# A change to a kernel

A Trainium2 kernel in raw Bass. Each change is traced through the code before it is run; then its result is given, and at the end why.

## The inputs

The reference program's inputs, by name, type and shape:

~~~text
L0_attn_x: float32 [16, 256, 128]
L0_attn_in_proj_w: float32 [512, 128]
L0_attn_conv_w: float32 [256, 1, 4]
L0_attn_conv_b: float32 [256]
L0_attn_x_proj_w: float32 [96, 256]
L0_attn_dt_proj_w: float32 [256, 64]
L0_attn_dt_proj_b: float32 [256]
L0_attn_A_log: float32 [256, 16]
L0_attn_D: float32 [256]
L0_attn_out_proj_w: float32 [128, 256]
L0_ffn_gate_w: float32 [8, 128]
L0_ffn_w1: float32 [8, 128, 512]
L0_ffn_b1: float32 [8, 512]
L0_ffn_w2: float32 [8, 512, 128]
L0_ffn_b2: float32 [8, 128]
L1_attn_w_qkv: float32 [384, 128]
L1_attn_b_qkv: float32 [384]
L1_attn_w_out: float32 [128, 128]
L1_attn_b_out: float32 [128]
L1_ffn_wqkv: float32 [2, 128, 1536]
L1_ffn_q_scale: float32 [2, 64]
L1_ffn_k_scale: float32 [2, 64]
L1_ffn_wo: float32 [2, 512, 128]
L1_ffn_ln_g: float32 [2, 128]
L1_ffn_ln_b: float32 [2, 128]
L1_ffn_w1: float32 [2, 128, 682]
L1_ffn_b1: float32 [2, 682]
L1_ffn_w2: float32 [2, 341, 128]
L1_ffn_b2: float32 [2, 128]
~~~

## The kernel

This version passes the check below. Parts that the changes do not touch are left out, as marked.

~~~python
import numpy as np
import concourse.bass as bass
from concourse import mybir
from contextlib import ExitStack
F32, BF16, I32, U32 = mybir.dt.float32, mybir.dt.bfloat16, mybir.dt.int32, mybir.dt.uint32
ALU = mybir.AluOpType
ACT = mybir.ActivationFunctionType
AX = mybir.AxisListType
P = 128
SEQS, L, DM = 16, 256, 128
NPAIR = SEQS // 2
T = 2 * L
TT = T // P
DI, NS, DC, DR = 256, 16, 4, 64
CH = DI // P
NG = 2
NQ = NS // NG
STEPS = NQ * CH
NE, DFF = 8, 512
FJ = DFF // P
NT = NPAIR * TT
GP = [0, 2, NPAIR]
GJ = [0, TT * GP[1] + NE - 1, NT + 2 * (NE - 1)]
NJ = GJ[2]
NW, ND = [3, 6], [2, 3]
EW = DFF + FJ * DM + FJ
GH, GD = 16, 8
HB = 4
BLOCKS = 2 * HB
LAY, LH, LD, WIN = 2, 8, 64, 64
INNER = LH * LD
HID = 341
HROWS = HID + 2
HC = [128, 128, HROWS - 256]
SW = P + L
SC = SW - WIN
SQ = 2 * P
SH = 4
OH = 4
OG = LH // OH
HD = LD // 2
H2 = LD // 2
LN_EPS = 1e-5
NEG = -3.0e38
LN_EXP, SIG, GELU, SILU = "natural_log_exp_and_others", "sigmoid_and_others", "gelu_and_others", "silu_and_others"
STAGES = {
# ... lines 47 to 66 left out
LANDS = {"PE": 0.27, "ACT": 0.12, "DVE": 0.12, "SP": 4.5, "POOL": 0.15}
LOAD_TIME = 1.29
CLOCK = 0.88
DUAL = ("m_du", "m_bx", "m_scan", "m_hc", "m_fin", "qn", "g_hd")
POOLED = ("g_sub", "qkv")
NEEDS = {"e_ln": "ln", "e_route": "ln", "m_weights": "ln", "m_dt": "ln", "m_ex": "ln", "f_ln": "ln", "g_norm": "ln", "g_ln": "ln", "g_pow": "ln",
         "norm": "ln", "pt": "ln", "rsum": "ln", "ln": "ln", "m_in": "silu", "g_tan": "tan", "gelu": "gelu"}
SWITCH = 127.0
LATER = {"down": 9, "e_down": 27, "e_lg": -177, "e_ln": 421, "e_load": -1379, "e_place": 30, "e_pre": -533, "e_route": -824,
         "e_scat": 827, "e_store": -1322, "e_tr": 261, "e_up": 40, "e_xn": -205, "e_xt": -160, "f_ln": 337, "f_tr": -1175,
         "f_xn": 125, "f_yg": 758, "g_av": 86, "g_avT": -766, "g_ev": -1332, "g_hd": -30, "g_ln": 728, "g_norm": -329, "g_oT":
         355, "g_out": 176, "g_pow": 587, "g_qkv": 73, "g_score": 51, "g_sq": 85, "g_sub": 1181, "g_tan": 60, "gelu": -398,
         "heads": 45, "hid": -32, "l_weights": 124, "ln": -103, "ln2": 5, "lnT": -6, "m_B": 636, "m_C": -449, "m_bx": 56,
         "m_dt": 27, "m_du": -6, "m_ex": -11, "m_fin": 286, "m_hc": 82, "m_in": -32, "m_load": 285, "m_out": -1531, "m_scan":
         1342, "m_sum": 17, "m_turn": -313, "m_weights": -862, "m_xp": 1631, "norm": -9, "oT": -3, "on": -102, "out": 152,
         "pt": -29, "pv": 73, "qkv": 47, "qn": -92, "score": -1, "shift": -37, "up": -72, "wo": 32, "x_load": 78, "zeros": 451}
STREAM = {("e", 0): 131, ("e", 1): 87, ("e", 2): 61, ("e", 3): 65, ("e", 4): 580, ("e", 5): 193, ("e", 6): 235,
          ("e", 7): 9, ("e", 8): -233, ("e", 9): -261, ("e", 10): 99, ("e", 11): -53, ("e", 12): -4, ("e", 13): 210,
          ("e", 14): -350, ("e", 15): 148, ("e", 16): -20, ("e", 17): -107, ("e", 18): 56, ("e", 19): -120,
          ("e", 20): 119, ("e", 21): 179, ("e", 22): -73, ("e", 23): -20, ("e", 24): -179, ("e", 25): 159, ("e", 26): 10,
          ("e", 27): 35, ("e", 28): -80, ("e", 29): 35, ("e", 30): -31, ("e", 31): -364, ("e", 32): -175, ("e", 33): -114,
          ("e", 34): -263, ("e", 35): -19, ("e", 36): 3, ("e", 37): -176, ("e", 38): -88, ("e", 39): -231, ("e", 40): -29,
          ("e", 41): 166, ("e", 42): -170, ("e", 43): 15, ("e", 44): 174, ("e", 45): -220, ("f", 0): -121, ("f", 1): 286,
          ("f", 2): 48, ("f", 3): -122, ("f", 4): -94, ("f", 5): -184, ("f", 6): 32, ("f", 7): -153, ("g", 0): 9,
          ("g", 1): -19, ("g", 2): -18, ("g", 3): 23, ("g", 4): -43, ("g", 5): -21, ("g", 6): 25, ("g", 7): -1,
          ("l", 0): 14, ("l", 1): 6, ("l", 2): -22, ("l", 3): -12, ("l", 4): 3, ("l", 5): -16, ("l", 6): 8,
          ("l", 7): -479, ("m", 0): 5, ("m", 1): 11, ("m", 2): 38, ("m", 3): 18, ("m", 4): -6, ("m", 5): 19,
          ("m", 6): -21, ("m", 7): 214, ("o", 0): -87, ("o", 1): -50, ("o", 2): -86, ("o", 3): -168, ("o", 4): 29,
          ("o", 5): 177, ("o", 6): 64, ("o", 7): 517, ("x", 0): 165, ("x", 1): 373, ("x", 2): 83, ("x", 3): 303,
          ("x", 4): -129, ("x", 5): 117, ("x", 6): 106, ("x", 7): -102, ("z", 0): -80}
LOADED = [15.0, 24.0]
BANKS = {"e_tr": 1, "e_xt": 1, "e_up": 1, "e_down": 1, "m_in": 1, "m_xp": 1, "m_dt": 1, "m_out": 1, "m_turn": 1, "f_tr": 1, "g_qkv": 1, "g_hd": 1,
         "g_score": 2, "g_avT": 1, "g_oT": 1, "g_out": 1, "shift": 1, "qkv": 1, "heads": 2, "score": 2, "pt": 2, "wo": 1, "ln": 1,
         "lnT": 1, "up": 1, "down": 1}
LAYER = ("shift qkv0 qkv2 qkv3 qkv5 norm qn0 heads0 qn1 heads1 score0 score1 pt0 pt1 rsum0 pv0 score2 score3 "
         "pt2 pt3 rsum1 pv1 on0 on1 wo ln ln2 lnT up0 up1 up2 gelu hid0 hid1 hid2 down")
LAYER = [(x.rstrip("0123456789"), int(x[-1])) if x[-1].isdigit() and x != "ln2" else (x, 0) for x in LAYER.split()]
def durations(unit):
    u, n, b, k = unit
    if u == "e_xt" and n >= GJ[1]:
        return [("PE", 0.11), ("DVE", 0.22)]
    if u == "e_up" and n >= GJ[1]:
        return [("PE", 0.89), ("DVE", 0.82)]
    if u == "m_in":
        return [("PE", 0.86), ("ACT", 0.62)] if k % 2 else [("PE", 0.86), ("DVE", 3.15), ("ACT", 0.62)]
    if u == "e_scat":
        return [("POOL", 1.5 * TT * (GP[n + 1] - GP[n]))]
    if u == "rsum" and k:
        return STAGES[u] + [("ACT", 1.2)]
    if u == "qkv":
        return [("PE", 0.86), ("ACT", 0.6)] if k % 3 else [("PE", 1.72), ("ACT", 1.02), ("DVE", 3.6), ("POOL", 2.36)]
    return STAGES[u]
def lands(unit, engine):
    return 2.0 if engine == "POOL" and unit[0] in ("e_scat", "f_yg") else LANDS[engine]
def stages(unit):
    return [(e, time / CLOCK if e == "PE" else time) for e, time in durations(unit)]
def stream(unit):
    u, n, b, k = unit
    if u in [x for x, _ in LAYER]:
        return "l", n // LAY
    return ("-" if u == "m_weights" else u[0][0]), n
def all_units():
    want, after = {}, {}
    def unit(time, what, *comes_after):
        what = what + (0,) * (4 - len(what))
        want[what] = time + LATER.get(what[0], 0.0) + STREAM.get(stream(what), 0.0)
        after[what] = [x + (0,) * (4 - len(x)) for x in comes_after]
# ... lines 134 to 139 left out
        t0 = GP[q] + 9 * q
# ... lines 141 to 146 left out
        t0 = 20 + 2.7 * (j - GJ[q]) + (FIRST + SECOND - 40) * q
# ... lines 148 to 157 left out
    for n in range(NPAIR):
        t0 = [2.5, FIRST][n] if n < 2 else FIRST + SECOND + 60 + PERIOD * (n - 2)
# ... lines 160 to 166 left out
            unit(t0 + 12 + c, ("m_dt", n, 0, c), ("m_xp", n))
            unit(t0 + 14 + c, ("m_du", n, 0, c), ("m_dt", n, 0, c))
        t1 = t0 + 18
        for q in range(NQ):
            last = CH * (q - 1) - 1
            unit(t0 + 10 + q, ("m_B", n, 0, q), ("m_xp", n), *[("m_bx", n, 0, last) for z in range(1) if q >= 2])
            unit(t0 + 10 + q, ("m_C", n, 0, q), ("m_xp", n), *[("m_hc", n, 0, last) for z in range(1) if q >= 2])
        for k in range(STEPS):
            q, c = divmod(k, CH)
            t2 = t1 + step * k
            unit(t2 - 4, ("m_ex", n, 0, k), ("m_du", n, 0, c), *[("m_scan", n, 0, k - 2) for z in range(1) if k >= 2])
            unit(t2, ("m_bx", n, 0, k), ("m_du", n, 0, 0), ("m_du", n, 0, 1), ("m_B", n, 0, q), *[("m_sum", n, 0, k - 2) for z in range(1) if k >= 2])
            unit(t2, ("m_scan", n, 0, k), ("m_bx", n, 0, k), ("m_ex", n, 0, k))
            unit(t2, ("m_hc", n, 0, k), ("m_scan", n, 0, k), ("m_C", n, 0, q))
            unit(t2, ("m_sum", n, 0, k), ("m_hc", n, 0, k), *[("m_sum", n, 0, k - 1) for z in range(1) if k])
        t3 = t1 + step * STEPS
        unit(t3 - 10, ("x_load", n), ("m_xp", n), *[("g_out", n - 2) for z in range(1) if n >= 2])
        for c in range(CH):
            unit(t3, ("m_turn", n, 0, c), ("m_sum", n, 0, STEPS - 2 + c))
            unit(t3, ("m_fin", n, 0, c), ("m_turn", n, 0, c))
        unit(t3, ("m_out", n), ("m_fin", n, 0, 0), ("m_fin", n, 0, 1), ("x_load", n))
    for i in range(NPAIR):
        start = EARLY + PERIOD * i
        last = GJ[1] if i < GP[1] else NJ
# ... lines 191 to 278 left out
EARLY, FIRST, SECOND, PERIOD = 100.0, 120.0, 124.0, 181.0
def landed(unit):
    return LOADED[0] if unit[0] == "e_ln" and unit[1] < GP[1] else LOADED[1] if unit[0] in ("e_ln", "m_weights") else 0.0
def bank_of(unit):
    u, n, b, k = unit
    if u == "e_lg":
        return ("logits", int(n >= GP[1]))
    if u == "m_sum":
        return ("y", n, k % CH)
    if u == "g_av":
        return ("av", n, b, k // 2)
    if u == "rsum":
        return ("r", n, b)
    return unit
def takes_banks(unit):
    u, n, b, k = unit
    if u == "qkv" and k % 3 == 0:
        return (0, 2)
    if u in BANKS:
        return (1 if u in ("g_hd", "m_turn") else 0, BANKS[u])
    if u == "g_av" and k % 2 == 0:
        return (1, 1)
    if u == "e_pre" or (u == "e_lg" and n in GP) or (u == "m_sum" and k < CH) or u == "pv" or (u == "rsum" and k == 0):
        return (0, 1)
    return None
def frees_banks(unit):
    u, n, b, k = unit
    if u == "e_route":
        return (0, ("logits", n))
    if u == "e_place":
        return (-1, ("e_pre", n, 0, 0))
    if u == "m_turn":
        return (0, ("y", n, k))
    if u == "m_fin":
        return (0, ("m_turn", n, b, k))
    if u == "g_ev":
        return (-1, ("av", n, b, k))
    if u == "rsum" and k:
        return (1, ("r", n, b))
    if u == "on":
        return (-1, ("pv", n, b, k))
    if u == "ln2":
        return (-1, ("ln",) + unit[1:])
    if u == "qkv" and k % 3 == 0:
        return (2, unit)
    if u in ("e_tr", "e_up", "m_in", "m_xp", "m_dt"):
        return (1, unit)
    if u == "hid":
        return (-1, ("up", n, b, k))
    if u in BANKS and u not in ("ln", "up"):
        return (-1, unit)
    return None
def holds(unit):
    u, n, b, k = unit
    takes, frees = {}, {}
    if u == "qkv" and k % 3 == 0:
        takes[2], frees[3] = ["rb"], ["rb"]
    return takes, frees
def schedule():
    want, after = all_units()
# ... lines 339 to 355 left out
    def line(unit, e):
        return series[unit[0], unit[2] if (unit[0], unit[3]) in LAYER else 0, e]
    def offer(unit, stage, time):
        engines[stages(unit)[stage][0]].append((unit, stage, time))
    def choose(unit, count):
        if count == 1:
            return sorted(idle[0:count]) if len(idle) >= count else None
        pairs = [[z, z + 1] for z in range(7) if z in idle and z + 1 in idle]
        return min(pairs, key=lambda x: max(idle.index(z) for z in x)) if pairs else None
    def may(unit, stage):
        if line(unit, stages(unit)[stage][0])[0] != unit:
            return False
        needs_banks = takes_banks(unit)
        if needs_banks and needs_banks[0] == stage and not choose(unit, needs_banks[1]):
            return False
        return not any(x in taken for x in holds(unit)[0].get(stage, []))
    def finish(unit, stage, time):
        frees = holds(unit)[1]
        last = stage == len(stages(unit)) - 1
# ... lines 375 to 444 left out
def order(plan, engine):
    return plan[engine]
def shared_before(plan):
    table = {}
    rb = (0, 0)
    for unit in order(plan, "DVE"):
        u, n, b, k = unit
        if u == "qkv" and k % 3 == 0:
            table["rb", unit] = rb
            rb = (b, 2 * n + k // 3 + 1)
    return table
class Tally:
    def __init__(self):
        self.n = 0
    def up(self, by=1):
        self.n += by
        return by
def build(nc, d, out):
    ctx = ExitStack()
    with ctx:
        def sb(name, shape, dt=F32):
            return ctx.enter_context(nc.sbuf_tensor(name, shape, dt))
        def sem(name):
            return ctx.enter_context(nc.semaphore(name))
        def sem2(name):
            return [sem(f"{name}_{b}") for b in range(2)]
        t, a, v, g, s = nc.tensor, nc.scalar, nc.vector, nc.gpsimd, nc.sync
        ps = ctx.enter_context(nc.psum_tensor("ps", [P, 8, 512], F32))[:]
        def bc(ap, shape):
            return ap.broadcast_to(shape)
        def tiles(bank):
            return bank.rearrange("p (t d) -> p t d", t=TT)
        def flat2(ap):
            return ap.rearrange("p a b -> p (a b)")
        xnT_d = nc.dram_tensor("xnT_d", (NPAIR, P, T), F32).ap()
        xs_d, y_d = [[nc.dram_tensor(f"{name}{q}", ((GJ[q + 1] - GJ[q]) * P, DM), F32).ap() for q in range(2)] for name in ("xs_d", "y_d")]
        bc_d = nc.dram_tensor("bc_d", (2, 2 * NS, T), F32).ap()
        first, mamba, later = [], [], []
        def load(name, shape, into=later):
            w = sb("w_" + name, shape)
            into.append((w[:], d[name]))
            return w
# ... lines 487 to 513 left out
        xs, zs, dtv, du = [mv[:, k * CH * T:(k + 1) * CH * T].rearrange("p (c t) -> p c t", c=CH) for k in range(4)]
        dA = [sb(f"dA{k}", [P, NG, T])[:] for k in range(2)]
        hB_ = sb("hB", [P, 2 * NG * T])
        hB = [hB_[:, k * NG * T:(k + 1) * NG * T].rearrange("p (n t) -> p n t", n=NG) for k in range(2)]
        BC = sb("BC", [P, 4 * NG * T])
        Bb, Cb = [[BC[:, (2 * w + k) * NG * T:(2 * w + k + 1) * NG * T].rearrange("p (n t) -> p n t", n=NG) for k in range(2)] for w in range(2)]
# ... lines 520 to 524 left out
        st6 = sb("st6", [P, TT, 6])
# ... lines 526 to 546 left out
        PT = [[None, sb(f"PT{b}", [P, 2, SC])[:]] for b in range(2)]
# ... lines 548 to 550 left out
            def __init__(self, of=arena, at=0):
                self.of, self.at = of, at
# ... lines 553 to 575 left out
        oT, hid, ga, hn, h2T = [], [], [], [], []
# ... lines 577 to 635 left out
        d_xm, d_x1, d_bc, d_B, d_C = sem("d_xm"), sem2("d_x1"), sem("d_bc"), sem2("d_B"), sem2("d_C")
        p_in, v_conv, a_xs, a_zs, p_xp, a_dbl = sem("p_in"), sem("v_conv"), sem("a_xs"), sem("a_zs"), sem("p_xp"), sem("a_dbl")
        a_abs, v_du = sem("a_abs"), sem("v_du")
        a_dA, v_bx, v_scan, v_hc, p_ys = sem("a_dA"), sem("v_bx"), sem("v_scan"), sem("v_hc"), sem("p_ys")
        a_yT, p_yc, v_yo, p_mo, v_mo = sem("a_yT"), sem("p_yc"), sem("v_yo"), sem("p_mo"), sem("v_mo")
# ... lines 641 to 643 left out
        p_gs, v_gs, a_ln, g_sub, a_at, v_vt, p_av, a_av = (sem("p_gs"), sem("v_gs"), sem("a_ln"), sem("g_sub"), sem("a_at"), sem("v_vt"),
                                                        sem("p_av"), sem("a_av"))
# ... lines 646 to 655 left out
        def into(unit, m=0):
            number = plan["banks"][bank_of(unit)][m]
            if number in done_with:
                t.wait_ge(*done_with[number])
        def read_by(unit, semaphore, value, m=0):
            done_with[plan["banks"][bank_of(unit)][m]] = (semaphore, value)
        table = [None]
        def use(*names):
            if table[0] not in names:
                a.preload_act_table_set(names[0])
                table[0] = names[0]
        def transpose(out_, in_):
            k = in_.shape[0]
            return t.transpose(out_, in_, ident[0:k, 0:k])
        def half_of(bank):
            return bank[:, 0:L].rearrange("p (t d) -> p t d", t=2)
        def x_of(n):
            return d["x"][n].rearrange("(t p) f -> p t f", p=P)
        def stores(j, z):
            return sum(1 for x_ in range(j) if made_in(x_) == z)
        def tile_group(j):
            return int(j >= GJ[1])
        def weights_in(j):
            at = [(x_ - GJ[tile_group(x_)]) % NW[tile_group(x_)] for x_ in range(j + 1)]
            return at[j], at.count(at[j])
        def made_in(j):
            return (j - GJ[tile_group(j)]) % ND[tile_group(j)]
        def head_rows(h):
            return slice(64 * (h % 2), 64 * (h % 2) + 64)
        plan = schedule()
        def bank(unit, m=0):
            return ps[:, plan["banks"][bank_of(unit)][m]]
        def two_banks(unit):
            z0, z1 = plan["banks"][unit]
            return ps[:, z0:z1 + 1:z1 - z0]
        before = shared_before(plan)
        all_first, all_wm, all_w = 16 * len(first), 16 * len(mamba), 16 * len(later)
        def sync_setup():
            for q in range(2):
                for n in range(GP[q], GP[q + 1]):
                    s.dma_start(xa[:, TT * n:TT * (n + 1)], x_of(n)).then_inc(d_x[q], 16)
                if q == 0:
                    for dst, src in mamba[0::2]:
                        s.dma_start(dst, src).then_inc(d_wm, 16)
            for dst, src in later[0::2]:
                s.dma_start(dst, src).then_inc(d_w, 16)
        def scalar_setup():
            for dst, src in first:
                a.dma_start(dst, src).then_inc(d_first, 16)
            for dst, src in mamba[1::2]:
                a.dma_start(dst, src).then_inc(d_wm, 16)
            for dst, src in later[1::2]:
                a.dma_start(dst, src).then_inc(d_w, 16)
            use(LN_EXP)
# ... lines 710 to 723 left out
        def vector_setup():
            v.memset(one_b[:, 0:1], 1.0)
            v.memset(one_b[:, 1:2], float(1.0 + np.pi / 2))
            v.memset(one_b[:, 2:3], LN_EPS).then_inc(v_set, 1)
            v.memset(ones_b, 1.0)
            v.memset(ones_row, 1.0)
            v.wait_ge(d_first, all_first)
            v.tensor_copy(before_b, w_before)
            v.tensor_copy(mask_b[:], mask)
            v.tensor_copy(maskT_b[:], maskT)
            v.tensor_copy(ident_b[:], ident).then_inc(v_set, 1)
        def mamba_weights():
            v.wait_ge(a_set, 1)
            v.tensor_scalar(a_neg[:], a_neg[:], -1.0, None, ALU.mult).then_inc(v_set, 1)
        def window_weights():
            v.wait_ge(d_w, all_w)
            for l in range(LAY):
                for k in range(2):
                    v.tensor_tensor(rot[:, l, k], rot[:, l, k], bc(qks[:, l, k].unsqueeze(1), [P, 2, 2, LD]), ALU.mult)
        def scalar_weights():
            a.wait_ge(d_wm, all_wm)
            use(LN_EXP)
            a.activation(a_neg[:], a_neg[:], ACT.Exp).then_inc(a_set, 1)
        def tensor_program():
            for u, i, b, k in order(plan, "PE"):
# ... lines 749 to 752 left out
                def lb(m=0):
                    return bank(unit, m)
# ... lines 755 to 824 left out
                    t.matmul(lb(), w_dt[:, k * P:(k + 1) * P], dbl[0:DR], start=True, stop=True).then_inc(p_xp, 1)
                    read_by(unit, a_abs, CH * i + k + 1)
                elif u == "m_sum":
                    q, c = divmod(k, CH)
                    if q == 0:
                        into(unit)
                    t.wait_ge(v_hc, STEPS * i + k + 1)
                    for j in range(NG):
                        for tt in range(TT):
                            e = t.matmul(lb()[:, tt * P:(tt + 1) * P], hB[k % 2][:, j, tt * P:(tt + 1) * P], ident, is_transpose=True,
                                         start=q == j == tt == 0, stop=q == NQ - 1 and j == NG - 1 and tt == TT - 1)
                    e.then_inc(p_ys, 1)
                    read_by(unit, a_yT, CH * i + c + 1)
                elif u == "m_turn":
                    t.wait_ge(a_yT, CH * i + k + 1)
                    into(unit)
                    for tt in range(TT):
# ... lines 842 to 1058 left out
        def scalar_program():
            for u, i, b, k in order(plan, "ACT"):
# ... lines 1061 to 1063 left out
                def lb(m=0):
                    return bank(unit, m)
# ... lines 1066 to 1074 left out
                elif u == "e_tr":
                    a.wait_ge(p_etr, i + 1)
                    a.activation(xnTa[:, i], lb(), ACT.Copy).then_inc(a_exT, 1)
                elif u == "e_route":
                    use(LN_EXP)
# ... lines 1080 to 1083 left out
                elif u == "e_xt":
                    a.wait_ge(p_xt, i + 1)
                    q = tile_group(i)
                    if i - GJ[q] >= ND[q]:
                        a.wait_ge(p_h, i - ND[q] + 1)
                    a.activation(xtT[q][made_in(i)], lb()[:, 0:P], ACT.Copy).then_inc(xt_turned, 1)
                elif u == "e_up":
                    a.wait_ge(p_h, i + 1)
# ... lines 1092 to 1109 left out
                elif u == "m_xp":
                    a.wait_ge(p_xp, 3 * i + 1)
                    a.activation(dbl, lb()[0:96], ACT.Copy).then_inc(a_dbl, 1)
                elif u == "m_dt":
                    use(LN_EXP)
                    a.wait_ge(p_xp, 3 * i + 2 + k)
                    if i:
                        a.wait_ge(a_dA, STEPS * i)
                    a.activation(dtv[:, k], lb(), ACT.Relu, bias=dt_b[:, k:k + 1])
                    if i:
                        a.wait_ge(p_ys, STEPS * i)
                    a.activation(tmp[:, k], lb(), ACT.Abs, bias=dt_b[:, k:k + 1]).then_inc(a_abs, 1)
                    a.wait_ge(a_abs, CH * i + k + 1)
                    a.activation(tmp[:, k], tmp[:, k], ACT.Exp, scale=-1.0).then_inc(a_own, na.up())
                    a.wait_ge(a_own, na.n)
                    a.activation(tmp[:, k], tmp[:, k], ACT.Ln, bias=one_b[:, 0:1]).then_inc(a_dbl, 1)
                elif u == "m_ex":
                    q, c = divmod(k, CH)
                    use(LN_EXP)
                    if STEPS * i + k >= 2:
                        a.wait_ge(v_scan, STEPS * i + k - 1)
                    if k < CH:
                        a.wait_ge(v_du, CH * i + c + 1)
                    if i == 0 and k == 0:
                        a.wait_ge(g_set, all_set)
# ... lines 1135 to 1138 left out
                                         scale=a_neg[:, c, q * NG + j:q * NG + j + 1])
                    e.then_inc(a_dA, 1)
                elif u == "m_turn":
                    a.wait_ge(p_ys, STEPS * (i + 1) - 1 + k)
                    a.activation(du[:, k], bank(("m_sum", i, 0, k)), ACT.Copy).then_inc(a_yT, 1)
                elif u == "f_ln":
                    use(LN_EXP)
                    a.wait_ge(v_fst, i + 1)
# ... lines 1147 to 1158 left out
                elif u == "g_hd":
# ... lines 1160 to 1164 left out
                    a.activation((gkT if w else gqT)[:, :, tt * P:(tt + 1) * P], lb().rearrange("p (a t) -> p a t", a=HB),
                                 ACT.Copy).then_inc(a_gh, 1)
                elif u == "g_ln":
                    m = BLOCKS * i + HB * b + k
# ... lines 1169 to 1177 left out
                elif u == "g_tan":
                    m = BLOCKS * i + HB * b + k
                    at = la[m % 2]
                    use(SIG, GELU, SILU)
                    a.wait_ge(g_sub, 2 * (m + 1))
                    a.activation(at, at, ACT.Tanh, scale=0.25).then_inc(a_own, na.up())
                    use(SIG)
# ... lines 1185 to 1199 left out
                elif u == "g_ev":
# ... lines 1201 to 1204 left out
                    if m == BLOCKS // 2 * i and i:
                        a.wait_ge(p_go, 2 * i)
                    a.activation(avS, bank(("g_av", i, b, 2 * k)), ACT.Copy).then_inc(a_av, 1)
                elif u == "g_oT":
                    a.wait_ge(p_go, 2 * i + 1)
                    a.activation(goT, lb(), ACT.Copy).then_inc(a_goT, 1)
                elif u == "shift":
                    a.wait_ge(p_sh[b], n + 1)
# ... lines 1213 to 1215 left out
                    a.activation(hT1[b][64:128, 0:1], one_b[64:128, 0:1], ACT.Copy, scale=0.0)
                    a.activation(hT1[b][64:128, 1:L], lb()[64:128, 0:L - 1], ACT.Copy).then_inc(a_hT[b], 1)
                elif u == "qkv":
                    tt, w = divmod(k, 3)
# ... lines 1220 to 1268 left out
        def vector_program():
            for u, i, b, k in order(plan, "DVE"):
# ... lines 1271 to 1274 left out
                def lb(m=0):
                    return bank(unit, m)
                if u == "e_ln":
                    for q in range(2):
                        if i == GP[q]:
                            v.wait_ge(d_x[q], 16 * (GP[q + 1] - GP[q]))
                    rows = range(TT * i, TT * (i + 1))
                    for tt in rows:
# ... lines 1283 to 1320 left out
                elif u == "m_in" and k % 2 == 0:
# ... lines 1322 to 1324 left out
                    if i:
                        v.wait_ge(p_mo, i)
                    v.tensor_scalar(o, src, conv_w[:, c, DC - 1:DC], conv_b[:, c:c + 1], ALU.mult, ALU.add).then_inc(v_own, nv.up())
                    for j in range(1, DC):
                        v.wait_ge(v_own, nv.n)
# ... lines 1330 to 1335 left out
                elif u == "m_du":
                    v.wait_ge(a_dbl, 3 * i + 2 + k)
                    v.tensor_tensor(dtv[:, k], dtv[:, k], tmp[:, k], ALU.add).then_inc(v_own, nv.up())
                    v.wait_ge(v_own, nv.n)
                    v.tensor_tensor(du[:, k], dtv[:, k], xs[:, k], ALU.mult).then_inc(v_du, 1)
                elif u == "m_bx":
                    q, c = divmod(k, CH)
                    m = STEPS * i + k
                    if m >= 2:
                        v.wait_ge(p_ys, m - 1)
                    if k < 2:
                        v.wait_ge(v_du, CH * (i + 1))
                        v.wait_ge(p_xp, 3 * (i + 1))
                        v.wait_ge(d_bc, 16 * (i + 1))
                    v.wait_ge(d_B[q % 2], 16 * ((NQ * i + q) // 2 + 1))
                    v.tensor_tensor(hB[k % 2], Bb[q % 2], bc(du[:, c:c + 1], [P, NG, T]), ALU.mult).then_inc(v_bx, 1)
                elif u == "m_scan":
                    m = STEPS * i + k
                    hf = flat2(hB[k % 2])
                    v.wait_ge(v_bx, m + 1)
                    v.wait_ge(a_dA, m + 1)
                    v.tensor_tensor_scan(hf, flat2(dA[k % 2]), hf, 0.0, ALU.mult, ALU.add).then_inc(v_scan, 1)
                elif u == "m_hc":
                    q, c = divmod(k, CH)
                    m = STEPS * i + k
                    v.wait_ge(v_scan, m + 1)
                    v.wait_ge(d_C[q % 2], 16 * ((NQ * i + q) // 2 + 1))
                    v.tensor_tensor(hB[k % 2], hB[k % 2], Cb[q % 2], ALU.mult).then_inc(v_hc, 1)
                elif u == "m_fin":
                    v.wait_ge(p_yc, CH * i + k + 1)
                    v.scalar_tensor_tensor(xs[:, k], xs[:, k], d_skip[:, k:k + 1], bank(("m_turn", i, 0, k)), ALU.mult, ALU.add).then_inc(v_own, nv.up())
                    v.wait_ge(v_own, nv.n)
                    v.wait_ge(a_zs, CH * i + k + 1)
                    v.tensor_tensor(xs[:, k], xs[:, k], zs[:, k], ALU.mult).then_inc(v_yo, 1)
                elif u == "m_out":
                    o = x1[i % 2]
# ... lines 1372 to 1374 left out
                elif u == "f_ln":
# ... lines 1376 to 1378 left out
                    for tt in range(TT):
                        v.scalar_tensor_tensor(o[:, tt], xn[i % 2][:, tt], prob[:, TT * i + tt:TT * i + tt + 1], o[:, tt],
                                               ALU.mult, ALU.add).then_inc(v_own, nv.up())
                    v.wait_ge(v_own, nv.n)
                    for tt in range(TT):
# ... lines 1384 to 1394 left out
                elif u == "f_tr":
                    v.wait_ge(p_xT, i + 1)
                    if i:
                        v.wait_ge(g_sub, 2 * (BLOCKS * i - 1))
                    v.tensor_copy(xnT, lb()).then_inc(v_xT, 1)
                elif u == "g_qkv":
# ... lines 1401 to 1403 left out
                elif u == "g_sq":
# ... lines 1405 to 1408 left out
                    v.wait_ge(v_own, nv.n)
                    v.tensor_scalar(gss, gss, 1e-24, None, ALU.max).then_inc(v_gss, 1)
                elif u == "g_hd":
                    m = 2 * TT * i + 4 * b + k
# ... lines 1413 to 1418 left out
                    v.tensor_tensor(gcol[:, :, 0:GD],
                                    gqk[:, tt, w * DM:(w + 1) * DM].rearrange("p (h e) -> p h e", e=GD),
                                    bc(gss[:, 2 * tt + w].unsqueeze(2), [P, GH, GD]), ALU.mult).then_inc(v_gh, 1)
                elif u == "g_score":
                    m, hb = BLOCKS * i + HB * b + k // 2, k // 2
                    if m >= 2:
                        v.wait_ge(g_sub, 2 * (m - 2) + k % 2 + 1)
                    v.wait_ge(p_gs, 2 * m + k % 2 + 1)
                    v.tensor_scalar(cl[m % 2][:, 2 * (k % 2):2 * (k % 2) + 2], two_banks(unit), -1.0 + 1e-7, 1.0 - 1e-7,
                                    ALU.max, ALU.min).then_inc(v_gs, 1)
                elif u == "g_av":
                    m = BLOCKS * i + HB * b + k
# ... lines 1431 to 1468 left out
                elif u == "qkv" and k % 3 == 0:
# ... lines 1470 to 1473 left out
                    C, S = rot[:, l, 0, k // 3], rot[:, l, 1, k // 3]
# ... lines 1475 to 1507 left out
                    v.tensor_tensor(o_, bank(("pv", i, b, k)).rearrange("p (w t) -> p w t", w=2), bc(oT[b][:, 2 * k + 1:2 * k + 2], [P, 2, L]), ALU.mult).then_inc(v_oT[b], 1)
# ... lines 1509 to 1526 left out
                        e = v.tensor_scalar(hn[b][:, h], half_of(bank(("ln", i, b, k)))[:, h], lst2[:, z, 0:1], lrstd[:, z:z + 1],
                                            ALU.subtract, ALU.mult)
# ... lines 1529 to 1535 left out
                    v.scalar_tensor_tensor(hid[b][0:mm, k], bank(("up", n, b, k))[0:mm, L:2 * L], f_b1[0:mm, l, 0, k:k + 1], ga[b][k][0:mm],
                                           ALU.add, ALU.mult).then_inc(v_hid[b], 1)
# ... lines 1538 to 1543 left out
            def by_tile(x_):
                return bc(x_.unsqueeze(2), [P, nt, NE])
# ... lines 1546 to 1592 left out
        def gpsimd_program():
            for u, i, b, k in order(plan, "POOL"):
# ... lines 1595 to 1600 left out
                elif u == "f_yg":
# ... lines 1602 to 1604 left out
                    if i == 0:
                        g.wait_ge(d_scat[1], 16 * (1 + TT * (GP[2] - GP[1])))
                        g.wait_ge(d_xnT[1], 16 * (NPAIR - 1))
                    if i >= 2:
# ... lines 1609 to 1614 left out
                elif u == "g_sub":
                    m = BLOCKS * i + HB * b + k // 2
                    half = slice(2 * (k % 2), 2 * (k % 2) + 2)
                    g.wait_ge(a_ln, m + 1)
                    g.tensor_tensor(la[m % 2][:, half], la[m % 2][:, half], cl[m % 2][:, half], ALU.subtract).then_inc(g_sub, 1)
                elif u == "qkv" and k % 3 == 0:
                    tt = 2 * b + k // 3
                    g.wait_ge(v_rot[b], 2 * n + k // 3 + 1)
                    g.tensor_tensor(qkr[:, tt], qkr[:, tt], rb, ALU.add).then_inc(g_rb[b], 1)
        def sync_program():
            for u, i, b, k in order(plan, "SP"):
# ... lines 1626 to 1628 left out
                elif u == "e_load":
                    q = tile_group(i)
                    if i == GJ[q]:
                        s.wait_ge(v_route[q], 4)
                        s.wait_ge(d_scat[q], 16 * (1 + TT * (GP[q + 1] - GP[q])))
                    if i == GJ[1]:
                        s.wait_ge(p_ys, 2 * STEPS)
                        s.wait_ge(p_y, GJ[1])
                    if i == GJ[1] + 3:
# ... lines 1638 to 1650 left out
                elif u == "m_load":
# ... lines 1652 to 1657 left out
                    if i:
                        s.wait_ge(p_ys, STEPS * i)
                        s.wait_ge(p_xp, 3 * i)
                        s.wait_ge(d_bc, 16 * i)
# ... lines 1662 to 1666 left out
                elif u == "m_xp":
                    s.wait_ge(a_dbl, 3 * i + 1)
                    if i >= 2:
                        for z in range(2):
                            s.wait_ge(d_B[z], 16 * NQ // 2 * (i - 1))
                            s.wait_ge(d_C[z], 16 * NQ // 2 * (i - 1))
                    s.dma_start(bc_d[i % 2], dbl[DR:96]).then_inc(d_bc, 16)
                elif u == "m_B":
                    m = NQ * i + k
                    s.wait_ge(d_bc, 16 * (i + 1))
                    if m >= 2:
                        s.wait_ge(v_bx, CH * (m - 1))
                    s.dma_start(Bb[k % 2], bc(bc_d[i % 2, k * NG:(k + 1) * NG].unsqueeze(0), [P, NG, T])).then_inc(d_B[k % 2], 16)
                elif u == "m_C":
                    m = NQ * i + k
                    s.wait_ge(d_bc, 16 * (i + 1))
                    if m >= 2:
                        s.wait_ge(v_hc, CH * (m - 1))
                    s.dma_start(Cb[k % 2], bc(bc_d[i % 2, NS + k * NG:NS + (k + 1) * NG].unsqueeze(0), [P, NG, T])).then_inc(d_C[k % 2], 16)
                elif u == "out":
                    s.wait_ge(v_ho, 2 * (i + 1))
                    s.dma_start(out[i].rearrange("(t p) f -> p t f", p=P), ho).then_inc(d_out, 16)
# ... lines 1689 to 1745 left out
def constants():
# ... lines 1747 to 1751 left out
    r["segment"] = np.broadcast_to(np.concatenate([np.tile(np.arange(n) > 0, NE) for n in counts]).astype(np.float32), (P, NE * NT))
    r["steps"] = np.broadcast_to(np.concatenate([np.tile(np.arange(n) * P, NE) for n in counts]).astype(np.float32), (P, NE * NT))
# ... lines 1754 to 1777 left out
def kernel(**inputs):
    import concourse.bacc as _bacc
    from concourse.bass_utils import run_bass_kernel_spmd as _run
    nc = _bacc.Bacc("TRN2", target_bir_lowering=False, num_devices=1)
    arrays = host_layout(inputs)
    d = {k: nc.dram_tensor("in_" + k, a.shape, mybir.dt.from_np(a.dtype), kind="ExternalInput").ap() for k, a in arrays.items()}
    out = nc.dram_tensor("out", (NPAIR, T, DM), F32, kind="ExternalOutput").ap()
    build(nc, d, out)
    r = _run(nc, [{"in_" + k: a for k, a in arrays.items()}], core_ids=[0])
    return r.results[0]["out"].reshape(SEQS, L, DM)
~~~

## The check

Each version is built for the chip and then run in the instruction-level simulator with its race detector on. The run must end, and the outputs must be finite and agree with the reference within bounds. A version can fail by a data race, a semaphore race, a deadlock, NaN or inf, wrong values, a read of memory that it has not written, or a refusal by the build. The simulator fills memory that was never written with NaN and refuses most reads of bytes that still belong to an earlier tile.

## Change 1, to the kernel above

~~~diff
--- before.py
+++ after.py
@@ -72,28 +72,31 @@
 NEEDS = {"e_ln": "ln", "e_route": "ln", "m_weights": "ln", "m_dt": "ln", "m_ex": "ln", "f_ln": "ln", "g_norm": "ln", "g_ln": "ln", "g_pow": "ln",
          "norm": "ln", "pt": "ln", "rsum": "ln", "ln": "ln", "m_in": "silu", "g_tan": "tan", "gelu": "gelu"}
 SWITCH = 127.0
-LATER = {"down": 9, "e_down": 27, "e_lg": -177, "e_ln": 421, "e_load": -1379, "e_place": 30, "e_pre": -533, "e_route": -824,
-         "e_scat": 827, "e_store": -1322, "e_tr": 261, "e_up": 40, "e_xn": -205, "e_xt": -160, "f_ln": 337, "f_tr": -1175,
-         "f_xn": 125, "f_yg": 758, "g_av": 86, "g_avT": -766, "g_ev": -1332, "g_hd": -30, "g_ln": 728, "g_norm": -329, "g_oT":
-         355, "g_out": 176, "g_pow": 587, "g_qkv": 73, "g_score": 51, "g_sq": 85, "g_sub": 1181, "g_tan": 60, "gelu": -398,
-         "heads": 45, "hid": -32, "l_weights": 124, "ln": -103, "ln2": 5, "lnT": -6, "m_B": 636, "m_C": -449, "m_bx": 56,
-         "m_dt": 27, "m_du": -6, "m_ex": -11, "m_fin": 286, "m_hc": 82, "m_in": -32, "m_load": 285, "m_out": -1531, "m_scan":
-         1342, "m_sum": 17, "m_turn": -313, "m_weights": -862, "m_xp": 1631, "norm": -9, "oT": -3, "on": -102, "out": 152,
-         "pt": -29, "pv": 73, "qkv": 47, "qn": -92, "score": -1, "shift": -37, "up": -72, "wo": 32, "x_load": 78, "zeros": 451}
-STREAM = {("e", 0): 131, ("e", 1): 87, ("e", 2): 61, ("e", 3): 65, ("e", 4): 580, ("e", 5): 193, ("e", 6): 235,
-          ("e", 7): 9, ("e", 8): -233, ("e", 9): -261, ("e", 10): 99, ("e", 11): -53, ("e", 12): -4, ("e", 13): 210,
-          ("e", 14): -350, ("e", 15): 148, ("e", 16): -20, ("e", 17): -107, ("e", 18): 56, ("e", 19): -120,
-          ("e", 20): 119, ("e", 21): 179, ("e", 22): -73, ("e", 23): -20, ("e", 24): -179, ("e", 25): 159, ("e", 26): 10,
-          ("e", 27): 35, ("e", 28): -80, ("e", 29): 35, ("e", 30): -31, ("e", 31): -364, ("e", 32): -175, ("e", 33): -114,
-          ("e", 34): -263, ("e", 35): -19, ("e", 36): 3, ("e", 37): -176, ("e", 38): -88, ("e", 39): -231, ("e", 40): -29,
-          ("e", 41): 166, ("e", 42): -170, ("e", 43): 15, ("e", 44): 174, ("e", 45): -220, ("f", 0): -121, ("f", 1): 286,
-          ("f", 2): 48, ("f", 3): -122, ("f", 4): -94, ("f", 5): -184, ("f", 6): 32, ("f", 7): -153, ("g", 0): 9,
-          ("g", 1): -19, ("g", 2): -18, ("g", 3): 23, ("g", 4): -43, ("g", 5): -21, ("g", 6): 25, ("g", 7): -1,
-          ("l", 0): 14, ("l", 1): 6, ("l", 2): -22, ("l", 3): -12, ("l", 4): 3, ("l", 5): -16, ("l", 6): 8,
-          ("l", 7): -479, ("m", 0): 5, ("m", 1): 11, ("m", 2): 38, ("m", 3): 18, ("m", 4): -6, ("m", 5): 19,
-          ("m", 6): -21, ("m", 7): 214, ("o", 0): -87, ("o", 1): -50, ("o", 2): -86, ("o", 3): -168, ("o", 4): 29,
-          ("o", 5): 177, ("o", 6): 64, ("o", 7): 517, ("x", 0): 165, ("x", 1): 373, ("x", 2): 83, ("x", 3): 303,
-          ("x", 4): -129, ("x", 5): 117, ("x", 6): 106, ("x", 7): -102, ("z", 0): -80}
+LATER = {"down": 24.763, "e_down": 2.854, "e_lg": -527.923, "e_ln": -47.549, "e_load": -1141.58, "e_place": 301.584, "e_pre": -69.939,
+         "e_route": -96.772, "e_scat": 776.234, "e_store": -1086.84, "e_tr": 123.218, "e_up": 51.438, "e_xn": -39.5, "e_xt": -439.919,
+         "f_ln": 728.245, "f_tr": -1344.64, "f_xn": 897.455, "f_yg": -216.18, "g_av": 84.952, "g_avT": -874.806, "g_ev": -592.979,
+         "g_hd": -36.694, "g_ln": 1158.03, "g_norm": -590.431, "g_oT": 540.373, "g_out": 890.253, "g_pow": 855.006, "g_qkv": 75.94,
+         "g_score": 48.714, "g_sq": -53.184, "g_sub": 477.056, "g_tan": 59.954, "gelu": -933.579, "heads": 42.059, "hid": -87.217,
+         "l_weights": -408.804, "ln": -70.709, "ln2": -5.905, "lnT": -21.866, "m_B": 129.039, "m_C": 197.688, "m_bx": 56.31,
+         "m_dt": 28.089, "m_du": 13.295, "m_ex": -6.828, "m_fin": 363.886, "m_hc": 193.362, "m_in": -48.525, "m_load": -990.542,
+         "m_out": -1640.26, "m_scan": 1257.59, "m_sum": 11.711, "m_turn": -1104.4, "m_weights": -151.849, "m_xp": 1620.41,
+         "norm": 13.735, "on": -767.341, "out": -329.652, "pt": -26.666, "pv": 66.852, "qkv": 46.923, "qn": -34.536, "rsum": -45.212,
+         "score": -2.916, "shift": -208.739, "up": -415.053, "wo": 22.046, "x_load": 375.334}
+STREAM = {("-", 0): 54.34, ("e", 0): -81.546, ("e", 1): 53.924, ("e", 2): -717.695, ("e", 3): 403.222, ("e", 4): 503.334, ("e", 5): 236.775,
+          ("e", 6): 562.67, ("e", 7): -103.191, ("e", 8): -871.912, ("e", 9): 634.745, ("e", 10): 79.436, ("e", 11): -9.543,
+          ("e", 12): -238.461, ("e", 13): 140.563, ("e", 14): -1178.15, ("e", 15): -32.979, ("e", 16): -615.441, ("e", 17): -59.387,
+          ("e", 18): -329.203, ("e", 19): 30.597, ("e", 20): -101.178, ("e", 21): 160.589, ("e", 22): -475.999, ("e", 23): -13.87,
+          ("e", 24): -343.315, ("e", 25): 118.764, ("e", 26): -416.473, ("e", 27): -47.17, ("e", 28): -186.037, ("e", 29): 406.87,
+          ("e", 30): -542.421, ("e", 31): -191.543, ("e", 32): -159.787, ("e", 33): -989.945, ("e", 34): -196.412, ("e", 35): -330.303,
+          ("e", 36): -7.537, ("e", 37): -42.708, ("e", 38): -662.356, ("e", 39): -162.533, ("e", 40): -206.7, ("e", 41): 133.41,
+          ("e", 42): 44.226, ("e", 43): -996.765, ("e", 44): -401.784, ("e", 45): -305.211, ("f", 0): -75.07, ("f", 1): 29.482,
+          ("f", 2): 80.584, ("f", 3): -256.844, ("f", 4): -125.982, ("f", 5): -83.169, ("f", 6): 297.621, ("f", 7): 27.902, ("g", 0): 6.046,
+          ("g", 1): -20.886, ("g", 2): -14.986, ("g", 3): 34.605, ("g", 4): -46.912, ("g", 5): -40.946, ("g", 6): 249.884, ("g", 7): -130.764,
+          ("l", 0): 10.968, ("l", 1): 3.221, ("l", 2): -19.262, ("l", 3): -6.865, ("l", 4): -13.683, ("l", 5): -31.853, ("l", 6): 12.66,
+          ("l", 7): -239.349, ("m", 0): -3.169, ("m", 1): 9.98, ("m", 2): 36.765, ("m", 3): 12.252, ("m", 4): -13.131, ("m", 5): 34.027,
+          ("m", 6): -48.47, ("m", 7): 211.566, ("o", 0): -554.082, ("o", 1): 61.783, ("o", 2): -247.405, ("o", 3): 70.981, ("o", 4): 20.85,
+          ("o", 5): -413.97, ("o", 6): -66.737, ("o", 7): 410.949, ("x", 0): 11.87, ("x", 1): 286.401, ("x", 2): -207.065, ("x", 3): -311.215,
+          ("x", 4): -150.436, ("x", 5): -358.118, ("x", 6): 124.01, ("x", 7): 43.331}
 LOADED = [15.0, 24.0]
 BANKS = {"e_tr": 1, "e_xt": 1, "e_up": 1, "e_down": 1, "m_in": 1, "m_xp": 1, "m_dt": 1, "m_out": 1, "m_turn": 1, "f_tr": 1, "g_qkv": 1, "g_hd": 1,
          "g_score": 2, "g_avT": 1, "g_oT": 1, "g_out": 1, "shift": 1, "qkv": 1, "heads": 2, "score": 2, "pt": 2, "wo": 1, "ln": 1,
@@ -101,6 +104,26 @@
 LAYER = ("shift qkv0 qkv2 qkv3 qkv5 norm qn0 heads0 qn1 heads1 score0 score1 pt0 pt1 rsum0 pv0 score2 score3 "
          "pt2 pt3 rsum1 pv1 on0 on1 wo ln ln2 lnT up0 up1 up2 gelu hid0 hid1 hid2 down")
 LAYER = [(x.rstrip("0123456789"), int(x[-1])) if x[-1].isdigit() and x != "ln2" else (x, 0) for x in LAYER.split()]
+BY_HALF = 2
+def step_of(n, k):
+    if n < BY_HALF:
+        return divmod(k, CH)
+    c, q = divmod(k, NQ)
+    return q, c
+def last_step(n, c):
+    return STEPS - CH + c if n < BY_HALF else NQ * (c + 1) - 1
+def loads_of(n):
+    return NQ if n < BY_HALF else STEPS
+def load_of(n, k):
+    return k // CH if n < BY_HALF else k
+def steps_free(n, j):
+    if n < BY_HALF:
+        return max(0, CH * (NQ * n + j - 1))
+    if j == 0:
+        return max(0, STEPS * n - (CH if n == BY_HALF else 1))
+    return STEPS * n + j - 1
+def loads_in(n, j):
+    return (sum(loads_of(x) for x in range(n)) + j) // 2 + 1
 def durations(unit):
     u, n, b, k = unit
     if u == "e_xt" and n >= GJ[1]:
@@ -167,22 +190,23 @@
             unit(t0 + 12 + c, ("m_dt", n, 0, c), ("m_xp", n))
             unit(t0 + 14 + c, ("m_du", n, 0, c), ("m_dt", n, 0, c))
         t1 = t0 + 18
-        for q in range(NQ):
-            last = CH * (q - 1) - 1
-            unit(t0 + 10 + q, ("m_B", n, 0, q), ("m_xp", n), *[("m_bx", n, 0, last) for z in range(1) if q >= 2])
-            unit(t0 + 10 + q, ("m_C", n, 0, q), ("m_xp", n), *[("m_hc", n, 0, last) for z in range(1) if q >= 2])
+        for j in range(loads_of(n)):
+            last = steps_free(n, j) - STEPS * n - 1
+            unit(t0 + 10 + j, ("m_B", n, 0, j), ("m_xp", n), *[("m_bx", n, 0, last) for z in range(1) if j >= 2])
+            unit(t0 + 10 + j, ("m_C", n, 0, j), ("m_xp", n), *[("m_hc", n, 0, last) for z in range(1) if j >= 2])
         for k in range(STEPS):
-            q, c = divmod(k, CH)
+            q, c = step_of(n, k)
+            j = load_of(n, k)
             t2 = t1 + step * k
             unit(t2 - 4, ("m_ex", n, 0, k), ("m_du", n, 0, c), *[("m_scan", n, 0, k - 2) for z in range(1) if k >= 2])
-            unit(t2, ("m_bx", n, 0, k), ("m_du", n, 0, 0), ("m_du", n, 0, 1), ("m_B", n, 0, q), *[("m_sum", n, 0, k - 2) for z in range(1) if k >= 2])
+            unit(t2, ("m_bx", n, 0, k), ("m_du", n, 0, 0), ("m_du", n, 0, 1), ("m_B", n, 0, j), *[("m_sum", n, 0, k - 2) for z in range(1) if k >= 2])
             unit(t2, ("m_scan", n, 0, k), ("m_bx", n, 0, k), ("m_ex", n, 0, k))
-            unit(t2, ("m_hc", n, 0, k), ("m_scan", n, 0, k), ("m_C", n, 0, q))
+            unit(t2, ("m_hc", n, 0, k), ("m_scan", n, 0, k), ("m_C", n, 0, j))
             unit(t2, ("m_sum", n, 0, k), ("m_hc", n, 0, k), *[("m_sum", n, 0, k - 1) for z in range(1) if k])
         t3 = t1 + step * STEPS
         unit(t3 - 10, ("x_load", n), ("m_xp", n), *[("g_out", n - 2) for z in range(1) if n >= 2])
         for c in range(CH):
-            unit(t3, ("m_turn", n, 0, c), ("m_sum", n, 0, STEPS - 2 + c))
+            unit(t3, ("m_turn", n, 0, c), ("m_sum", n, 0, last_step(n, c)))
             unit(t3, ("m_fin", n, 0, c), ("m_turn", n, 0, c))
         unit(t3, ("m_out", n), ("m_fin", n, 0, 0), ("m_fin", n, 0, 1), ("x_load", n))
     for i in range(NPAIR):
@@ -284,7 +308,7 @@
     if u == "e_lg":
         return ("logits", int(n >= GP[1]))
     if u == "m_sum":
-        return ("y", n, k % CH)
+        return ("y", n, step_of(n, k)[1])
     if u == "g_av":
         return ("av", n, b, k // 2)
     if u == "rsum":
@@ -298,7 +322,7 @@
         return (1 if u in ("g_hd", "m_turn") else 0, BANKS[u])
     if u == "g_av" and k % 2 == 0:
         return (1, 1)
-    if u == "e_pre" or (u == "e_lg" and n in GP) or (u == "m_sum" and k < CH) or u == "pv" or (u == "rsum" and k == 0):
+    if u == "e_pre" or (u == "e_lg" and n in GP) or (u == "m_sum" and step_of(n, k)[0] == 0) or u == "pv" or (u == "rsum" and k == 0):
         return (0, 1)
     return None
 def frees_banks(unit):
@@ -825,7 +849,7 @@
                     t.matmul(lb(), w_dt[:, k * P:(k + 1) * P], dbl[0:DR], start=True, stop=True).then_inc(p_xp, 1)
                     read_by(unit, a_abs, CH * i + k + 1)
                 elif u == "m_sum":
-                    q, c = divmod(k, CH)
+                    q, c = step_of(i, k)
                     if q == 0:
                         into(unit)
                     t.wait_ge(v_hc, STEPS * i + k + 1)
@@ -1124,11 +1148,11 @@
                     a.wait_ge(a_own, na.n)
                     a.activation(tmp[:, k], tmp[:, k], ACT.Ln, bias=one_b[:, 0:1]).then_inc(a_dbl, 1)
                 elif u == "m_ex":
-                    q, c = divmod(k, CH)
+                    q, c = step_of(i, k)
                     use(LN_EXP)
                     if STEPS * i + k >= 2:
                         a.wait_ge(v_scan, STEPS * i + k - 1)
-                    if k < CH:
+                    if q == 0:
                         a.wait_ge(v_du, CH * i + c + 1)
                     if i == 0 and k == 0:
                         a.wait_ge(g_set, all_set)
@@ -1139,8 +1163,8 @@
                                          scale=a_neg[:, c, q * NG + j:q * NG + j + 1])
                     e.then_inc(a_dA, 1)
                 elif u == "m_turn":
-                    a.wait_ge(p_ys, STEPS * (i + 1) - 1 + k)
-                    a.activation(du[:, k], bank(("m_sum", i, 0, k)), ACT.Copy).then_inc(a_yT, 1)
+                    a.wait_ge(p_ys, STEPS * i + last_step(i, k) + 1)
+                    a.activation(du[:, k], bank(("m_sum", i, 0, last_step(i, k))), ACT.Copy).then_inc(a_yT, 1)
                 elif u == "f_ln":
                     use(LN_EXP)
                     a.wait_ge(v_fst, i + 1)
@@ -1339,7 +1363,7 @@
                     v.wait_ge(v_own, nv.n)
                     v.tensor_tensor(du[:, k], dtv[:, k], xs[:, k], ALU.mult).then_inc(v_du, 1)
                 elif u == "m_bx":
-                    q, c = divmod(k, CH)
+                    c, j = step_of(i, k)[1], load_of(i, k)
                     m = STEPS * i + k
                     if m >= 2:
                         v.wait_ge(p_ys, m - 1)
@@ -1347,8 +1371,8 @@
                         v.wait_ge(v_du, CH * (i + 1))
                         v.wait_ge(p_xp, 3 * (i + 1))
                         v.wait_ge(d_bc, 16 * (i + 1))
-                    v.wait_ge(d_B[q % 2], 16 * ((NQ * i + q) // 2 + 1))
-                    v.tensor_tensor(hB[k % 2], Bb[q % 2], bc(du[:, c:c + 1], [P, NG, T]), ALU.mult).then_inc(v_bx, 1)
+                    v.wait_ge(d_B[j % 2], 16 * loads_in(i, j))
+                    v.tensor_tensor(hB[k % 2], Bb[j % 2], bc(du[:, c:c + 1], [P, NG, T]), ALU.mult).then_inc(v_bx, 1)
                 elif u == "m_scan":
                     m = STEPS * i + k
                     hf = flat2(hB[k % 2])
@@ -1356,11 +1380,11 @@
                     v.wait_ge(a_dA, m + 1)
                     v.tensor_tensor_scan(hf, flat2(dA[k % 2]), hf, 0.0, ALU.mult, ALU.add).then_inc(v_scan, 1)
                 elif u == "m_hc":
-                    q, c = divmod(k, CH)
+                    j = load_of(i, k)
                     m = STEPS * i + k
                     v.wait_ge(v_scan, m + 1)
-                    v.wait_ge(d_C[q % 2], 16 * ((NQ * i + q) // 2 + 1))
-                    v.tensor_tensor(hB[k % 2], hB[k % 2], Cb[q % 2], ALU.mult).then_inc(v_hc, 1)
+                    v.wait_ge(d_C[j % 2], 16 * loads_in(i, j))
+                    v.tensor_tensor(hB[k % 2], hB[k % 2], Cb[j % 2], ALU.mult).then_inc(v_hc, 1)
                 elif u == "m_fin":
                     v.wait_ge(p_yc, CH * i + k + 1)
                     v.scalar_tensor_tensor(xs[:, k], xs[:, k], d_skip[:, k:k + 1], bank(("m_turn", i, 0, k)), ALU.mult, ALU.add).then_inc(v_own, nv.up())
@@ -1668,21 +1692,21 @@
                     s.wait_ge(a_dbl, 3 * i + 1)
                     if i >= 2:
                         for z in range(2):
-                            s.wait_ge(d_B[z], 16 * NQ // 2 * (i - 1))
-                            s.wait_ge(d_C[z], 16 * NQ // 2 * (i - 1))
+                            s.wait_ge(d_B[z], 16 * (loads_in(i - 1, 0) - 1))
+                            s.wait_ge(d_C[z], 16 * (loads_in(i - 1, 0) - 1))
                     s.dma_start(bc_d[i % 2], dbl[DR:96]).then_inc(d_bc, 16)
                 elif u == "m_B":
-                    m = NQ * i + k
+                    q = step_of(i, k)[0] if loads_of(i) == STEPS else k
                     s.wait_ge(d_bc, 16 * (i + 1))
-                    if m >= 2:
-                        s.wait_ge(v_bx, CH * (m - 1))
-                    s.dma_start(Bb[k % 2], bc(bc_d[i % 2, k * NG:(k + 1) * NG].unsqueeze(0), [P, NG, T])).then_inc(d_B[k % 2], 16)
+                    if steps_free(i, k):
+                        s.wait_ge(v_bx, steps_free(i, k))
+                    s.dma_start(Bb[k % 2], bc(bc_d[i % 2, q * NG:(q + 1) * NG].unsqueeze(0), [P, NG, T])).then_inc(d_B[k % 2], 16)
                 elif u == "m_C":
-                    m = NQ * i + k
+                    q = step_of(i, k)[0] if loads_of(i) == STEPS else k
                     s.wait_ge(d_bc, 16 * (i + 1))
-                    if m >= 2:
-                        s.wait_ge(v_hc, CH * (m - 1))
-                    s.dma_start(Cb[k % 2], bc(bc_d[i % 2, NS + k * NG:NS + (k + 1) * NG].unsqueeze(0), [P, NG, T])).then_inc(d_C[k % 2], 16)
+                    if steps_free(i, k):
+                        s.wait_ge(v_hc, steps_free(i, k))
+                    s.dma_start(Cb[k % 2], bc(bc_d[i % 2, NS + q * NG:NS + (q + 1) * NG].unsqueeze(0), [P, NG, T])).then_inc(d_C[k % 2], 16)
                 elif u == "out":
                     s.wait_ge(v_ho, 2 * (i + 1))
                     s.dma_start(out[i].rearrange("(t p) f -> p t f", p=P), ho).then_inc(d_out, 16)
~~~

### Trace

1. The hunks in order.
- `LATER`, `STREAM`: scheduler priorities only. `oT`, `zeros`, `("z", 0)` drop out; `rsum` and `("-", 0)` appear.
- New helpers `step_of`, `last_step`, `loads_of`, `load_of`, `steps_free`, `loads_in`, split at `BY_HALF = 2`.
- `all_units`: `m_B`/`m_C` become 8 or 16 units per pair; `m_turn` follows `last_step`.
- `bank_of`, `takes_banks`: `m_sum` bank key and the step that takes it.
- PE `m_sum`: q, c.
- ACT `m_ex`: q, c and the `v_du` wait. ACT `m_turn`: the `p_ys` wait and bank.
- DVE `m_bx`, `m_hc`: `Bb`/`Cb` slot and `d_B`/`d_C` counts.
- SP `m_xp`, `m_B`, `m_C`: waits and DRAM slices of `bc_d`.

2. Values of the step map. `NQ = 8`, `CH = 2`, `STEPS = 16`. For n<2, k=5 gives q=2, c=1, as before. For n>=2, `c, q = divmod(k, NQ)` returned as `q, c`: k=0 is (0,0), k=7 is (7,0), k=8 is (0,1), k=15 is (7,1). All sixteen (q,c) occur once. `last_step` gives 14 and 15 for n<2, 7 and 15 later; each is the q=7 step of its c.

3. Do the y banks still hold a whole accumulation group? For n=2, `m_sum` k=0 takes `("y", 2, 0)`, k=8 takes `("y", 2, 1)`, and `into` runs at exactly those steps because both test q==0. `start=q==j==tt==0` fires once per bank; `stop` at q=7. The outputs are fp32, so the non-accumulating form of narrow transposes named by the Trainium skill's PSUM page is not involved. `m_turn` frees `("y", n, k)` with k=c, the same key.

4. Can ACT read a y bank while PE still writes it? `m_turn` k=0 at i=2 waits `p_ys` >= 32+7+1 = 40, the count after k=7. k=1 waits 48. For i=0 the values are 15 and 16, equal to the old `STEPS*(i+1)-1+k`. `bank(("m_sum", i, 0, last_step(i, k)))` resolves through `bank_of` to c=k. At 40, later PE writes go to the other y bank. Reuse waits on `a_yT` through `read_by`, value `CH*i+c+1`: 5 and 6 at i=2. Closed for both banks.

5. `m_turn` now can write `du[:, 0]` midway through the pair; does a later step read it? `m_bx` k=8..15 reads `du[:, 1:2]`. The c=0 readers are k=0..7, and `p_ys` 40 follows `v_hc` 40, which follows `v_scan` and `v_bx` for that step. `m_fin` k=0 likewise may rewrite `xs[:, 0]` early; the readers of `xs` in `m_du` are finished, since `m_bx` k<2 waits `v_du` >= `CH*(i+1)`, and `m_fin` shares DVE and waits `p_yc`, behind that chain. The next pair's `m_du` comes behind `m_in`'s `p_mo` wait, so PE has finished with `du`.

6. `m_ex`: is `dtv[:, c]` finished at its first use? First uses are k=0 and k=8 at i=2; `if q == 0` waits `v_du` >= 5 and 6. For n<2 q==0 is k=0,1, the old condition. The scale index uses the same q. `dA[k%2]` is guarded by `v_scan` >= 16i+k-1, which frees step k-2. Next pair's `dtv` write waits `a_dA` >= `STEPS*i`.

7. The B/C slots. At i=1, load j is global 8+j and overwrites load 6+j of that count; `steps_free` = 2(7+j): j=0 gives 14, correct because load 6 of pair 0 ends with step 13. At i=2, j=0 overwrites load 6 of pair 1, steps 12 and 13: 16+14 = 30, and the code gives 32-2 = 30. j=1 gives 32, all of pair 1. j=2 gives 33, step 0 of pair 2. j=15 gives 46, step 13. At i=3, j=0 gives 48-1 = 47, step 14 of pair 2. Each is exact, and `v_hc` has the same step counts.

8. Arrival counts. `loads_in(2,0)` = 16//2+1 = 9: four per parity from each of pairs 0 and 1, then one. j=15 gives 31//2+1 = 16, and `loads_in(3,0)` = 32//2+1 = 17. Can two DMAs on one `d_B` slot be in flight, the partial-count hazard of the DMA page in the Trainium skill? A load waits for a `v_bx` value whose step waited for the preceding load on that slot to complete. Not possible, across pair boundaries included. `d_C` with `v_hc` closes the same way.

9. `bc_d[i % 2]` overwrite by `m_xp`. At i=2, `loads_in(1,0)-1` = 4, value 64, pair 0's loads. At i=3: 8, value 128. At i=4: `loads_in(3,0)-1` = 16, value 256 = 4+4+8 loads per slot, through pair 2. Correct. `m_B` reads q = k%8 for i>=2, rows `q*NG` up to 16; `m_C` up to 32. In bounds, after `d_bc`.

10. Could the SP queue block for ever? `m_B` j>=2 comes after `m_bx` of `last`: n=2, j=2 gives 33-32-1 = 0, and j=15 gives 13; n=0, j=2 gives 1. `m_bx` k comes after `m_B` j=`load_of`, so for n>=2 load j needs step j-2 and step j needs load j, and for n<2 load j needs step 2j-3 and step k needs load k//2: acyclic. For j<2 the waits concern the preceding pair, and `m_load` waits `p_ys` >= `STEPS*i` earlier in the chain. `m_ex` k=8 has `m_du` c=1 as predecessor.

11. Priorities. Lookups use `.get(..., 0.0)`, so missing keys are harmless. Bank choice and `use` tables follow the new plan through `done_with` and program order. `schedule` is partly left out, so its choice under these numbers cannot be checked; the printed per-unit waits carry the ordering.

12. Forecast. No fault was found. The riskiest new access is the load into `Bb[0]` at i=2, j=0, closed by `s.wait_ge(v_bx, steps_free(i, k))` at 30; next is the early `du[:, 0]` write, closed by `p_ys` 40. Residual risk lies in the new priorities meeting unseen schedule lines. A pass is expected.

Verdict before the run: it passes the check (chance of passing: 88 in 100).

### Result

The version passed the check. It also gave the right result on a Trainium2 chip.

## Why change 1 passed

A near version produced NaN or inf:

~~~text
NonfiniteError: st6 has 252 nonfinite elements, 32.8125%
~~~

From that version to this one (the hunks that bear on the fault; one other is left out):

~~~diff
--- before.py
+++ after.py
@@ -1162,5 +1165,5 @@
                 elif u == "m_turn":
                     a.wait_ge(p_ys, STEPS * i + last_step(i, k) + 1)
-                    a.activation(du[:, k], bank(("m_sum", i, 0, k)), ACT.Copy).then_inc(a_yT, 1)
+                    a.activation(du[:, k], bank(("m_sum", i, 0, last_step(i, k))), ACT.Copy).then_inc(a_yT, 1)
                 elif u == "f_ln":
                     use(LN_EXP)
~~~

The easiest place to break was the bank that ACT's `m_turn` reads. `bank_of` now keys `m_sum` by `("y", n, step_of(n, k)[1])`. For n<2, steps 0 and 1 give c=0 and c=1, so `("m_sum", i, 0, k)` named the right banks. For n>=2 both steps give c=0; c=1 starts at step 8. `bank(("m_sum", i, 0, last_step(i, k)))` uses steps 7 and 15, hence c=0 and c=1.

The near version kept `k`. From pair 2 on, `m_turn` k=1 waited for `p_ys` >= `16*i+16` but copied the c=0 bank into `du[:, 1]`. `m_turn` k=0 had already freed that bank (`frees_banks` returns `("y", n, k)`), so another unit could own it, and the finished c=1 bank was never copied. The message gives 252 nonfinite elements of `st6`, 32.8125%, that is 252 of 768 = 128 x 6, one row tile of statistics. It does not name the bank; the path from foreign or unfinished bank contents to `st6` is likely. The versions also differ in one hunk that is not printed, which the listing sets apart from those that bear on the fault.

Deciding rule, from the code: the reader must name a step whose c is its own.

The other orders hold by exact counts: `steps_free` 30, 32, 33 at i=2 and `loads_in` 9, 16, 17.

The trace in hindsight. Step 4 decided it: it resolved `bank(("m_sum", i, 0, last_step(i, k)))` to c=k and checked `p_ys` 40 and 48 and `a_yT` 5 and 6. Step 12 ranked the `Bb[0]` load and the `du[:, 0]` write above this operand, which is the place the near version broke. Step 11 rested on the left-out parts of `schedule`, and step 5's end on the left-out `m_out` and `m_in` lines behind `p_mo`; the pass settles those doubts for the new priorities in the simulator, and the stated chip run gave the right result.

To carry over. When a change reorders loop steps and the buffer key is derived from the step, evaluate the key for each consumer that names its buffer by a step number, in both orders, and compare the result with the bank its wait covers.
